# A change to a kernel

A Trainium2 kernel in Tile. Each change is traced through the code before it is run; then its result is given, and at the end why.

## The inputs

From the reference program:

~~~python
kernel_name = 'mk_gps_d4_gnn_r16_3df359'
~~~

The reference program's inputs, by name, type and shape:

~~~text
x: float32 [512, 768]
src: int32 [16384]
dst: int32 [16384]
L0_gnn_W1: float32 [768, 6144]
L0_gnn_a_src1: float32 [8, 768]
L0_gnn_a_dst1: float32 [8, 768]
L0_gnn_b1: float32 [6144]
L0_gnn_W2: float32 [6144, 768]
L0_gnn_a_src2: float32 [1, 768]
L0_gnn_a_dst2: float32 [1, 768]
L0_gnn_b2: float32 [768]
L0_mix_ln1_g: float32 [768]
L0_mix_ln1_b: float32 [768]
L0_mix_qkv_w: float32 [768, 2304]
L0_mix_qkv_b: float32 [2304]
L0_mix_w_orf: float32 [12, 64, 384]
L0_mix_proj_w: float32 [768, 768]
L0_mix_proj_b: float32 [768]
L0_mix_ln2_g: float32 [768]
L0_mix_ln2_b: float32 [768]
L0_mix_fc1_w: float32 [768, 3072]
L0_mix_fc1_b: float32 [3072]
L0_mix_fc2_w: float32 [3072, 768]
L0_mix_fc2_b: float32 [768]
L0_ffn_input_ids: int32 [1, 128]
L0_ffn_gate_w: float32 [768, 8]
L0_ffn_gate_bias: float32 [8]
L0_ffn_w1: float32 [8, 768, 192]
L0_ffn_w2: float32 [8, 192, 768]
L0_ffn_w3: float32 [8, 768, 192]
L0_ffn_w1s: float32 [768, 192]
L0_ffn_w2s: float32 [192, 768]
L0_ffn_w3s: float32 [768, 192]
L1_gnn_W1: float32 [768, 768]
L1_gnn_a_src1: float32 [8, 96]
L1_gnn_a_dst1: float32 [8, 96]
L1_gnn_b1: float32 [768]
L1_gnn_W2: float32 [768, 768]
L1_gnn_a_src2: float32 [1, 768]
L1_gnn_a_dst2: float32 [1, 768]
L1_gnn_b2: float32 [768]
L1_mix_ln_gamma: float32 [768]
L1_mix_ln_beta: float32 [768]
L1_mix_w_qkv: float32 [2304, 768]
L1_mix_w_proj: float32 [768, 768]
L1_mix_b_proj: float32 [768]
L1_ffn_fc1_w: float32 [192, 768]
L1_ffn_fc1_b: float32 [192]
L1_ffn_fc2_w: float32 [768, 192]
L1_ffn_fc2_b: float32 [768]
L1_ffn_gate_pair: float32 [6, 2, 768]
L1_ffn_atom_in_w: float32 [5, 192, 768]
L1_ffn_atom_in_b: float32 [5, 192]
L1_ffn_atom_out_w: float32 [5, 768, 192]
L1_ffn_atom_out_b: float32 [5, 768]
L1_ffn_balance_bias: float32 [6, 2]
L2_gnn_W: float32 [768, 768]
L2_gnn_b: float32 [768]
L2_mix_Wq: float32 [768, 768]
L2_mix_bq: float32 [768]
L2_mix_Wk: float32 [768, 768]
L2_mix_bk: float32 [768]
L2_mix_Wv: float32 [768, 768]
L2_mix_bv: float32 [768]
L2_mix_Wo: float32 [768, 768]
L2_mix_bo: float32 [768]
L2_ffn_shared_gate: float32 [768, 1536]
L2_ffn_shared_up: float32 [768, 1536]
L2_ffn_shared_down: float32 [1536, 768]
L2_ffn_routed_gate: float32 [3, 768, 1536]
L2_ffn_routed_up: float32 [3, 768, 1536]
L2_ffn_routed_down: float32 [3, 1536, 768]
L2_ffn_router_w: float32 [768, 3]
L2_ffn_routing_bias: float32 [3]
L3_gnn_W: float32 [768, 768]
L3_gnn_b: float32 [768]
L3_mix_qkv_w: float32 [768, 2304]
L3_mix_qkv_b: float32 [2304]
L3_mix_proj_w: float32 [768, 768]
L3_mix_proj_b: float32 [768]
L3_mix_fc1_w: float32 [768, 3072]
L3_mix_fc1_b: float32 [3072]
L3_mix_fc2_w: float32 [3072, 768]
L3_mix_fc2_b: float32 [768]
L3_mix_ln1_w: float32 [768]
L3_mix_ln1_b: float32 [768]
L3_mix_ln2_w: float32 [768]
L3_mix_ln2_b: float32 [768]
L3_ffn_router_w: float32 [768, 8]
L3_ffn_w1: float32 [8, 768, 192]
L3_ffn_b1: float32 [8, 192]
L3_ffn_w2: float32 [8, 192, 768]
L3_ffn_b2: float32 [8, 768]
~~~

## The kernel

This version passes the check below. Parts that the changes do not touch are left out, as marked.

~~~python
import math
from contextlib import ExitStack
import concourse.bass as bass
import concourse.tile as tile
from concourse import mybir
from concourse.bass import ts
from concourse.masks import make_identity
from concourse._compat import with_exitstack
FP = mybir.dt.float32
BF = mybir.dt.bfloat16
HF = mybir.dt.float16
I32 = mybir.dt.int32
# ... lines 13 to 15 left out
P = 128
N = 512
D = 768
NT = N // P
KC = D // P
HC = D // 2
# ... lines 22 to 24 left out
HD = 64
BIG = 1.0e30
# ... lines 27 to 48 left out
for _name, _, _, _len, _rows in _COLS:
# ... lines 50 to 85 left out
def kernel_body(ctx: ExitStack, tc: tile.TileContext, a: dict, out: bass.AP):
    nc = tc.nc
    V, S, G, T = nc.vector, nc.scalar, nc.gpsimd, nc.tensor
    PSUM = bass.MemoryType.PSUM
    const = ctx.enter_context(tc.tile_pool(name="const", bufs=1))
    wpool = ctx.enter_context(tc.tile_pool(name="weights", bufs=3))
    bigp = ctx.enter_context(tc.tile_pool(name="big", bufs=6))
    rowp = ctx.enter_context(tc.tile_pool(name="rows", bufs=3))
    small = ctx.enter_context(tc.tile_pool(name="small", bufs=4))
    psp = ctx.enter_context(tc.tile_pool(name="psum", bufs=8, space=PSUM))
    def psum():
        return psp.tile([P, 512], FP, tag="ps", name="ps")
    def token_major(name):
        return bigp.tile([P, NT, D], FP, tag="big", name=name)
    def feature_major(name):
        return bigp.tile([P, KC, N], FP, tag="big", name=name)
    def tiny(*shape, name="tiny"):
        return small.tile([P, *shape], FP, tag=name, name=name)
    def weights(src, p=P):
        k, n = src.shape[0] // p, src.shape[1]
        w = wpool.tile([P, KC * D], FP, tag="w", name="w")
        v = w[:, : k * n].rearrange("p (k n) -> p k n", k=k)
        nc.sync.dma_start(v[:p], src.rearrange("(k p) n -> p k n", p=p))
        return v
    def spread(src, offset, n, parts=P):
        return bass.AP(tensor=src.tensor, offset=src.offset + offset, ap=[[0, parts], [1, n]])
    def row(name):
        r = rowp.tile([P, D], FP, tag="row", name="row")
        nc.sync.dma_start(r, spread(a["rows"], _ROW_AT[name] * D, D))
        return r
# ... lines 116 to 119 left out
    def col(name, i=0, p=P):
        c = _COL_AT[name] + i
        return cols[:p, c : c + 1]
# ... lines 123 to 126 left out
    before = const.tile([P, 8, 8], FP, name="before")
    G.memset(before, 1.0)
    G.affine_select(out=before, in_=before, compare_op=ALU.is_gt, fill=0.0, base=0,
                    pattern=[[1, 8], [-1, 8]], channel_multiplier=0)
    turn = [0]
    def evacuate(dst, src):
        turn[0] ^= 1
        if turn[0]:
            S.copy(dst, src)
        else:
            V.tensor_copy(dst, src)
    def layernorm(src, dst, eps):
        st = tiny(NT, 2, 6, name="ln_st")
        mv = tiny(NT, 2, name="ln_mv")
        for t in range(NT):
            for c in range(2):
                V.bn_stats(st[:, t, c, :], src[:, t, ts(c, HC)])
            V.bn_aggr(mv[:, t, :], st[:, t].rearrange("p a b -> p (a b)"))
        var = tiny(NT, name="ln_var")
        V.tensor_scalar(var, mv[:, :, 1], eps, None, op0=ALU.add)
        rs = tiny(NT, name="ln_rs")
        S.activation(rs, var, AF.Sqrt)
        V.reciprocal(rs, rs)
        nw = tiny(NT, name="ln_nw")
        V.tensor_mul(nw, rs, rs)
        V.tensor_mul(nw, nw, var)
        V.tensor_scalar(nw, nw, -0.5, 1.5, op0=ALU.mult, op1=ALU.add)
        V.tensor_mul(rs, rs, nw)
# ... lines 155 to 163 stand in the diff
            if gain is None:
                evacuate(dst[:, k, :], ps)
# ... lines 166 to 172 stand in the diff
        for k in range(n):
            T.matmul(ps[:width], w[:, k, f : f + width], xT[:, k, :], start=k == 0, stop=k == n - 1)
        return ps[:width]
    def token_product(parts, w_of, use):
        n = len(parts)
        for t in range(NT):
            for c in range(2):
                ps = psum()[:, :HC]
                for k in range(n):
                    T.matmul(ps, parts[k][:, ts(t, P)], w_of(k)[:, ts(c, HC)],
                             start=k == 0, stop=k == n - 1)
                use(t, c, ps)
    def by_chunk(xT):
        return [xT[:, k, :] for k in range(xT.shape[1])]
    def add_to_x(t, c, ps):
        V.tensor_add(x[:, t, ts(c, HC)], x[:, t, ts(c, HC)], ps)
    def add_row_to(dst, r):
        for t in range(NT):
            G.tensor_add(dst[:, t, :], dst[:, t, :], r)
    def row_of(colv, n=P):
        ps = psum()
# ... lines 194 to 209 left out
        w = small.tile([P, KC, e], FP, tag="rt_w", name="rt_w", bufs=2)
        nc.sync.dma_start(w, w_dram.rearrange("(k p) e -> p k e", p=P))
        ps = psum()[:, : NT * e].rearrange("p (t e) -> p t e", t=NT)
# ... lines 213 to 216 left out
    def elu_plus_one(dst, ps, bias, tmp):
        r = tmp.tile([P, N], FP, tag="elu_r", name="elu_r")
        q = tmp.tile([P, N], FP, tag="elu_q", name="elu_q")
        w = ps.shape[0]
        if bias is None:
            V.tensor_scalar(r[:w], ps, 0.0, None, op0=ALU.min)
            S.activation(q[:w], ps, AF.Relu)
        else:
            V.tensor_scalar(r[:w], ps, bias, 0.0, op0=ALU.add, op1=ALU.min)
            S.activation(q[:w], ps, AF.Relu, bias=bias)
        S.activation(r[:w], r[:w], AF.Exp)
        return r[:w], q[:w]
    counts = tc.tile_pool(name="counts", bufs=1, side="right")
# ... lines 230 to 235 stand in the diff
        nc.sync.dma_start(ei[:, 1, :], a["dst"].rearrange("(p j) -> p j", p=P))
        ef = gp.tile([P, 2, EC], FP, name="ef")
        V.tensor_copy(ef, ei)
        nodes = gp.tile([P, N], HF, name="nodes")
        G.iota(nodes, pattern=[[1, N]], base=0, channel_multiplier=0,
               allow_small_or_imprecise_dtypes=True)
        acc = [psum() for _ in range(NT)]
        for j in range(EC):
            oh = op.tile([P, 2, N], BF, name="oh")
            for i in range(2):
                V.tensor_scalar(oh[:, i, :], nodes, ef[:, i, j : j + 1], None, op0=ALU.is_equal)
            for t in range(NT):
                T.matmul(acc[t], oh[:, 1, ts(t, P)], oh[:, 0, :], start=j == 0, stop=j == EC - 1)
# ... lines 249 to 255 stand in the diff
        for t in range(NT):
            V.tensor_tensor_reduce(w[:, t, :], srow, off[:, t, :], 1.0, -3.0e38,
                                   ALU.add, ALU.max, mx[:, t : t + 1])
        V.tensor_add(mx, mx, dst4)
        nm = tiny(NT, name="ga_nm")
        V.scalar_tensor_tensor(nm, mx, 0.2, mx, op0=ALU.mult, op1=ALU.max)
# ... lines 262 to 275 left out
    def by_source(w, gp):
        wT = gp.tile([P, NT, N], FP, tag="edge_wT", name="edge_wT", bufs=2)
        for s in range(NT):
            ps = psum()
            for t in range(NT):
                T.transpose(ps[:, ts(t, P)], w[:, t, ts(s, P)], ident)
            evacuate(wT[:, s, :], ps)
        return wT
    def node_scores(h, r, gp):
        sc = tiny(NT, name="ga_sc")
        junk = gp.tile([P, D], BF, tag="ga_junk", name="ga_junk", bufs=1)
        for t in range(NT):
            V.scalar_tensor_tensor(junk, h[:, t, :], 1.0, r, op0=ALU.mult, op1=ALU.mult,
                                   accum_out=sc[:, t : t + 1])
        return sc
# ... lines 291 to 313 stand in the diff
            tt = pool.tile([P, 3, h, HC], FP, tag="tw", name="tw")
            b11, b12 = w[:, :h, :HC], w[:, :h, HC:]
            b21, b22 = w[:, h:, :HC], w[:, h:, HC:]
            G.tensor_sub(tt[:, 0], b22, b12)
            G.tensor_sub(b12, b12, b11)
            G.tensor_sub(tt[:, 1], b22, b12)
            G.tensor_sub(tt[:, 2], b21, tt[:, 1])
            self.b11, self.b21, self.b22 = b11, b21, b22
            self.t = [None, b12, tt[:, 1], tt[:, 0], tt[:, 2]]
    held = []
    def staged(first, second):
        first()
        if held:
# ... lines 327 to 333 stand in the diff
                if start:
                    banks[name] = psum()[:, :HT]
                for k in range(KC // 2):
                    T.matmul(banks[name], b[:, k, ts(c, P)], a[:, k, :], start=start and k == 0,
# ... lines 338 to 353 stand in the diff
            def second(c=c, run=run, banks=banks):
                run("y", A.a22, B.t[4], False, True)
# ... lines 356 to 363 stand in the diff
                if start:
                    banks[name] = psum()[:, :HC]
# ... lines 366 to 389 stand in the diff
    xn = token_major("xn")
    layernorm(x, xn, 1e-5)
    xnT = transposed(xn, "xnT")
    add_row_to(x, row("g0_b2"))
    with tc.tile_pool(name="gat0", bufs=2) as gp:
        h2 = token_major("h2")
# ... lines 396 to 404 left out
        def project(i, gT):
            w2 = weights(a["L0_gnn_W2"][i * D : (i + 1) * D, :])
            def use(t, c, ps):
                if i == 0:
                    evacuate(h2[:, t, ts(c, HC)], ps)
                else:
                    V.tensor_add(h2[:, t, ts(c, HC)], h2[:, t, ts(c, HC)], ps)
            token_product(by_chunk(gT), lambda k: w2[:, k, :], use)
        for i in range(9):
            if i < 8:
                w1 = weights(a["L0_gnn_W1"][:, i * D : (i + 1) * D])
                h = token_major("h")
                token_product(by_chunk(xnT), lambda k: w1[:, k, :],
                              lambda t, c, ps: evacuate(h[:, t, ts(c, HC)], ps))
                s4 = node_scores(h, row(f"g0_as{i}"), gp)
                d4 = node_scores(h, row(f"g0_ad{i}"), gp)
# ... lines 421 to 481 stand in the diff
            own, other = slice(i * HD, (i + 1) * HD), slice((1 - i) * HD, (2 - i) * HD)
            nc.sync.dma_start(wf_t[own, i::2, :], orf[i])
            G.memset(wf_t[other, i::2, :], -0.5)
        lnm = const.tile([P, 1], FP, name="lnm")
        G.memset(lnm, -0.5 * math.log(M))
        sb = const.tile([P, 2 * KC], FP, name="sb")
        V.tensor_scalar(sb, cols[:, _COL_AT["m0_qk"] : _COL_AT["m0_qk"] + 2 * KC], SCALE, None,
                        op0=ALU.mult)
        def scaled(w, f, part, name):
            ps = feature_product(w, yT, f * P)
            st = pp.tile([P, 2, N], FP, tag=name, name=name)
            bias = col("m0_qk", part * KC + f)
            sbias = sb[:, part * KC + f : part * KC + f + 1]
            for i in range(2):
                own, other = slice(i * HD, (i + 1) * HD), slice((1 - i) * HD, (2 - i) * HD)
                V.tensor_scalar(st[own, i, :], ps[own], bias[own], SCALE, op0=ALU.add, op1=ALU.mult)
# ... lines 498 to 505 stand in the diff
            for i in range(2):
                own, other = slice(i * HD, (i + 1) * HD), slice((1 - i) * HD, (2 - i) * HD)
                hw = wf_t[:, 2 * f + i, :]
                kf = bigp.tile([P, NT, M], FP, tag="big", name="kf")
                for t in range(NT):
                    ps = psum()[:, :M]
# ... lines 512 to 518 left out
                kv = pp.tile([P, MC, P], FP, name="kv")
# ... lines 520 to 525 left out
                V.tensor_copy(kv, ps[:, : MC * P].rearrange("p (m d) -> p m d", m=MC))
                ps = psum()
                for m in range(MC):
                    T.matmul(ps, kv[:, m, :], qf[:, m, :], start=m == 0, stop=m == MC - 1)
                S.copy(num[own], ps[own])
# ... lines 531 to 541 stand in the diff
        nc.sync.dma_start(gb, spread(a["L0_ffn_gate_bias"], 0, E))
        lg = tiny(NT, E, name="lg")
        V.tensor_copy(lg, router(xfT, a["L0_ffn_gate_w"], E))
        ex, u, big, sm = (tiny(NT, E, name=n) for n in ("sp_e", "sp_u", "sp_b", "sp_s"))
        S.activation(ex, lg, AF.Abs)
        S.activation(ex, ex, AF.Exp, scale=-1.0)
        V.tensor_scalar(u, ex, 1.0, None, op0=ALU.add)
# ... lines 549 to 553 left out
        V.tensor_scalar(u, ex, 0.01, None, op0=ALU.is_lt)
# ... lines 555 to 557 left out
        V.tensor_scalar(lg, lg, 0.0, None, op0=ALU.max)
# ... lines 559 to 563 left out
        V.tensor_scalar(sel, sel, 2.0, None, op0=ALU.is_lt)
# ... lines 565 to 571 left out
        ps = psum()
        for t in range(NT):
            T.transpose(ps[:E, ts(t, P)], sc[:, t, :], ident)
        scT = fp.tile([P, N], FP, name="scT", bufs=1)
        V.tensor_copy(scT[:E], ps[:E])
        own8 = fp.tile([E, 2 * D], FP, name="own8", bufs=1)
        G.memset(own8, 1.0)
        G.affine_select(out=own8, in_=own8, compare_op=ALU.is_ge, fill=0.0, base=0,
# ... lines 580 to 611 stand in the diff
                      lambda k: w2b[:, 0, :] if k == 0 else w2[:HD, 2, :], add_to_x)
    xn = token_major("xn")
    layernorm(x, xn, 1e-5)
# ... lines 615 to 621 stand in the diff
                      lambda t, c, ps: evacuate(h[:, t, ts(c, HC)], ps))
        sd = []
        for name in ("g1_as1", "g1_ad1"):
            r = row(name)
            sc = tiny(8, NT, name=name)
            for t in range(NT):
                pr = rowp.tile([P, D], FP, tag="row", name="pr")
                G.tensor_mul(pr, h[:, t, :], r)
                V.tensor_reduce(sc[:, :, t], pr.rearrange("p (h c) -> p h c", h=8), AX.X, ALU.add)
# ... lines 631 to 637 stand in the diff
            elu(gT[i // 4][:HW, i % 4, :], ps, col("g1_b1", i, HW), gp)
        w2 = [weights(a["L1_gnn_W2"][i * 384 : (i + 1) * 384, :], HW) for i in range(2)]
# ... lines 640 to 704 stand in the diff
    with tc.tile_pool(name="ffn1", bufs=1) as fp:
        NCLS, NA, H = 6, 5, 192
        C = NCLS
        w1 = weights(a["L1_ffn_fc1_w"])
        hid = feature_major("hid")
        for f, width in ((0, P), (1, HD)):
# ... lines 711 to 762 left out
        for dst in range(NA):
# ... lines 764 to 771 left out
        ps = psum()[:HW, : 2 * NA * C].rearrange("p (k n) -> p k n", k=2 * NA)
# ... lines 773 to 776 left out
        ps = psum()[:NA, :C]
# ... lines 778 to 789 left out
        w2 = weights(a["L1_ffn_fc2_w"], HD)
# ... lines 791 to 793 left out
        def use(t, c, ps):
            V.tensor_add(po[:, t, ts(c, HC)], ps, r[:, ts(c, HC)])
        token_product([hid[:, 0, :], hid[:HD, 1, :]],
                      lambda k: w2b[:, 0, :] if k == 0 else w2[:HD, 2, :], use)
        V.tensor_copy(po[:C, 0, :], cls)
        for t in range(NT):
# ... lines 800 to 815 stand in the diff
    V.tensor_mul(nw, dinv, dinv)
# ... lines 817 to 846 stand in the diff
        nc.sync.dma_start(rb, spread(a["L2_ffn_routing_bias"], 0, E))
        pr = tiny(NT, E, name="pr")
        V.tensor_add(pr, router(xfT, a["L2_ffn_router_w"], E), rb[:, None, :].to_broadcast([P, NT, E]))
        S.activation(pr, pr, AF.Sigmoid)
        sel = ranks(pr, E)
        V.tensor_scalar(sel, sel, 2.0, None, op0=ALU.is_lt)
        V.tensor_mul(pr, pr, sel)
        tot = tiny(NT, name="tot")
# ... lines 855 to 867 stand in the diff
                h = part(c, i, j)
                if more is not None:
                    V.tensor_add(h, more, ps)
                    ps = h
                S.activation(h, ps, AF.Silu)
            def multiplied(c, i, j, ps, more):
                h = part(c, i, j)
                if more is not None:
                    V.tensor_add(more, more, ps)
                    ps = more
# ... lines 878 to 886 stand in the diff
                xc = x[:, t, ts(j, HC)]
                if e == 0:
                    V.tensor_add(xc, xc, ps)
                else:
                    V.scalar_tensor_tensor(xc, ps, pr[:, t, e - 1 : e], xc, op0=ALU.mult, op1=ALU.add)
            strassen_token(sums, SplitB(weights(down[ts(g, D), :]), fp), add)
        pending = None
        for e in range(E + 1):
            for g in range(2):
                stages = up_part(e, g)
                next(stages)
                if pending:
                    down_part(*pending)
                pending = e, g, next(stages)
        down_part(*pending)
# ... lines 902 to 918 stand in the diff
    with tc.tile_pool(name="ffn3", bufs=1) as fp:
        E, CAP = 8, N // 8
        lg = tiny(NT, E, name="lg")
        mx = tiny(NT, name="mx")
        ps = router(xfT, a["L3_ffn_router_w"], E)
# ... lines 924 to 932 left out
        V.tensor_scalar(mask, mask, 1.0, None, op0=ALU.is_lt)
        upto = fp.tile([P, P], FP, name="upto")
        G.memset(upto, 1.0)
        G.affine_select(out=upto, in_=upto, compare_op=ALU.is_ge, fill=0.0, base=0,
                        pattern=[[1, P]], channel_multiplier=-1)
        ones = fp.tile([P, P], FP, name="ones")
        G.memset(ones, 1.0)
        ps = psum()[:, : NT * E].rearrange("p (t e) -> p t e", t=NT)
# ... lines 941 to 947 left out
        V.tensor_scalar(keep, pos, float(CAP), None, op0=ALU.is_lt)
        V.tensor_mul(keep, keep, mask)
        kept = tiny(NT, name="kept")
        V.tensor_reduce(kept, keep, AX.X, ALU.add)
        V.tensor_mul(gate, gate, kept)
        base = fp.tile([P, E], FP, name="base")
        G.iota(base, pattern=[[CAP, E]], base=1, channel_multiplier=0,
               allow_small_or_imprecise_dtypes=True)
        V.tensor_add(pos, pos, base[:, None, :].to_broadcast([P, NT, E]))
        V.tensor_mul(pos, pos, keep)
        slot = tiny(NT, name="slot")
# ... lines 959 to 961 left out
        G.iota(places, pattern=[[1, N]], base=0, channel_multiplier=0,
               allow_small_or_imprecise_dtypes=True)
        pid = fp.tile([P, NT], FP, name="pid")
        G.iota(pid, pattern=[[P, NT]], base=0, channel_multiplier=1,
               allow_small_or_imprecise_dtypes=True)
# ... lines 967 to 978 left out
        b2 = token_major("b2")
# ... lines 980 to 982 left out
        hid = feature_major("hid")
        for g in range(2):
            w1 = weights(a["L3_ffn_w1"][:, ts(g, D)])
            for f, width, bname in ((0, P, "f3_b1a"), (1, HD, "f3_b1b")):
# ... lines 987 to 991 left out
                for j in range(4):
                    e = 4 * g + j
                    S.activation(hid[:width, f, ts(e, CAP)], ps[:, ts(j, CAP)], AF.Gelu_apprx_tanh,
                                 bias=col(bname, e, width))
        ys = token_major("ys")
# ... lines 997 to 1011 left out
        def use(t, c, ps):
            xc = x[:, t, ts(c, HC)]
            V.scalar_tensor_tensor(xc, ps, gate[:, t : t + 1], xc, op0=ALU.mult, op1=ALU.add)
            if c == 1:
                nc.sync.dma_start(out[ts(t, P), :], x[:, t, :])
# ... lines 1017 to 1045 left out
    for name, src, first, n, rows in _COLS:
# ... lines 1047 to 1050 left out
    b1 = got["L3_ffn_b1"]
# ... lines 1052 to 1076 left out
~~~

## The check

Each version is built for the chip and then run in the instruction-level simulator with its race detector on. The run must end, and the outputs must be finite and agree with the reference within bounds. A version can fail by a data race, a semaphore race, a deadlock, NaN or inf, wrong values, a read of memory that it has not written, or a refusal by the build. The simulator fills memory that was never written with NaN and refuses most reads of bytes that still belong to an earlier tile. Tile gives a tile its slot at its first write; tiles of one tag take their slots in the order in which the code first writes them, while other ready work may be reordered; a deadlock over slots is found when the kernel is built.

## Change 1, to the kernel above

~~~diff
--- before.py
+++ after.py
@@ -155,9 +155,10 @@
         for t in range(NT):
             V.tensor_scalar(dst[:, t, :], src[:, t, :], mv[:, t, 0:1], rs[:, t : t + 1],
                             op0=ALU.subtract, op1=ALU.mult)
-    def transposed(src, name, gain=None, bias=None):
+    def transposed(src, name, gain=None, bias=None, sums=False):
         dst = feature_major(name)
-        for k in range(KC):
+        split = SplitA(dst, V, False) if sums else None
+        for k in (0, 3, 1, 4, 2, 5):
             ps = psum()
             for t in range(NT):
                 T.transpose(ps[:, ts(t, P)], src[:, t, ts(k, P)], ident)
@@ -166,7 +167,9 @@
             else:
                 V.tensor_scalar(dst[:, k, :], ps, col(gain, k), col(bias, k),
                                 op0=ALU.mult, op1=ALU.add)
-        return dst
+            if sums and k >= KC // 2:
+                split.sums(k - KC // 2)
+        return (dst, split) if sums else dst
     def feature_product(w, xT, f, width=P):
         ps = psum()
         n = xT.shape[1]
@@ -230,6 +233,11 @@
     gone = counts.__enter__()
     cnt = gone.tile([P, NT, N], FP, name="cnt")
     off = gone.tile([P, NT, N], BF, name="off")
+    cnt_dram = tc.dram_tile([P, NT, N], FP, name="cnt_dram")
+    def reloaded(pool):
+        c = pool.tile([P, NT, N], FP, name="cnt")
+        nc.sync.dma_start(c, cnt_dram)
+        return c
     with tc.tile_pool(name="graph", bufs=1) as gp, tc.tile_pool(name="onehot", bufs=6) as op:
         ei = gp.tile([P, 2, EC], I32, name="ei")
         nc.sync.dma_start(ei[:, 0, :], a["src"].rearrange("(p j) -> p j", p=P))
@@ -249,7 +257,8 @@
         for t in range(NT):
             S.copy(cnt[:, t, :], acc[t])
             V.tensor_scalar(off[:, t, :], cnt[:, t, :], 0.0, -BIG, op0=ALU.is_equal, op1=ALU.mult)
-    def edge_weights(src4, dst4, gp):
+        nc.sync.dma_start(cnt_dram, cnt)
+    def edge_weights(src4, dst4, gp, cnt, off):
         srow = row_of(src4)
         w = gp.tile([P, NT, N], FP, tag="edge_w", name="edge_w", bufs=1)
         mx = tiny(NT, name="ga_mx")
@@ -291,23 +300,28 @@
     def elu(dst, ps, bias, tmp):
         r, q = elu_plus_one(dst, ps, bias, tmp)
         V.scalar_tensor_tensor(dst, r, -1.0, q, op0=ALU.add, op1=ALU.add)
-    def last_gat(h, as_row, ad_row, gp):
+    def last_gat(h, as_row, ad_row, gp, cnt, off):
         s4, d4 = node_scores(h, row(as_row), gp), node_scores(h, row(ad_row), gp)
-        wT = by_source(edge_weights(s4, d4, gp), gp)
+        wT = by_source(edge_weights(s4, d4, gp, cnt, off), gp)
         token_product(by_chunk(wT), lambda s: h[:, s, :], add_to_x)
     HT = N // 2
     class SplitA:
-        def __init__(self, xT, eng):
-            st = bigp.tile([P, 4, KC // 2, HT], FP, tag="big", name="sx")
+        def __init__(self, xT, eng, ready=True):
             h = KC // 2
-            a11, a12 = xT[:, :h, :HT], xT[:, h:, :HT]
-            a21, a22 = xT[:, :h, HT:], xT[:, h:, HT:]
-            eng.tensor_add(st[:, 0], a21, a22)
-            eng.tensor_sub(st[:, 1], st[:, 0], a11)
-            eng.tensor_sub(st[:, 2], a11, a21)
-            eng.tensor_sub(st[:, 3], a12, st[:, 1])
-            self.a11, self.a12, self.a22 = a11, a12, a22
-            self.s = [None] + [st[:, i] for i in range(4)]
+            self.st = bigp.tile([P, 4, h, HT], FP, tag="big", name="sx")
+            self.eng = eng
+            self.a11, self.a12 = xT[:, :h, :HT], xT[:, h:, :HT]
+            self.a21, self.a22 = xT[:, :h, HT:], xT[:, h:, HT:]
+            self.s = [None] + [self.st[:, i] for i in range(4)]
+            if ready:
+                for k in range(h):
+                    self.sums(k)
+        def sums(self, k):
+            st, eng = self.st[:, :, k, :], self.eng
+            eng.tensor_add(st[:, 0], self.a21[:, k], self.a22[:, k])
+            eng.tensor_sub(st[:, 1], st[:, 0], self.a11[:, k])
+            eng.tensor_sub(st[:, 3], self.a12[:, k], st[:, 1])
+            eng.tensor_sub(st[:, 2], self.a11[:, k], self.a21[:, k])
     class SplitB:
         def __init__(self, w, pool):
             h = KC // 2
@@ -327,7 +341,7 @@
             held.pop()()
         if second:
             held.append(second)
-    def strassen_feature(A, B, use, pool):
+    def strassen_feature(A, B, use, pool, then=None):
         for c in range(KC // 2):
             banks = {}
             def run(name, a, b, start, stop, banks=banks, c=c):
@@ -338,16 +352,16 @@
                              stop=k == KC // 2 - 1, skip_group_check=True)
             def first(c=c, run=run, banks=banks):
                 run("x", A.a11, B.b11, True, False)
-                p1 = pool.tile([P, HT], FP, tag="st_p1", name="st_p1", bufs=3)
+                p1 = pool.tile([P, HC], FP, tag="st_p1", name="st_p1")[:, :HT]
                 S.copy(p1, banks["x"])
                 run("y", A.s[2], B.t[2], True, False)
-                u2 = pool.tile([P, HT], FP, tag="st_u2", name="st_u2", bufs=3)
+                u2 = pool.tile([P, HC], FP, tag="st_u2", name="st_u2")[:, :HT]
                 V.tensor_add(u2, p1, banks["y"])
                 run("z", A.s[1], B.t[1], True, False)
                 run("x", A.a12, B.b21, False, True)
                 use(c, 0, 0, banks["x"], None)
                 run("y", A.s[3], B.t[3], False, False)
-                u3 = pool.tile([P, HT], FP, tag="st_u3", name="st_u3", bufs=3)
+                u3 = pool.tile([P, HC], FP, tag="st_u3", name="st_u3")[:, :HT]
                 V.tensor_add(u3, p1, banks["y"])
                 use(c, 1, 1, banks["z"], u3)
                 banks["p1"], banks["u2"] = p1, u2
@@ -356,8 +370,10 @@
                 use(c, 1, 0, banks["y"], banks["p1"])
                 run("z", A.s[4], B.b22, False, True)
                 use(c, 0, 1, banks["z"], banks["u2"])
+                if then:
+                    then(c)
             staged(first, second)
-    def strassen_token(A, B, add):
+    def strassen_token(A, B, add=None, use=None, pool=None):
         for m in range(2):
             banks = {}
             def run(name, a, b, start, stop, banks=banks, m=m):
@@ -366,24 +382,53 @@
                 for k in range(KC // 2):
                     T.matmul(banks[name], a[:, k, ts(m, P)], b[:, k, :], start=start and k == 0,
                              stop=k == KC // 2 - 1, skip_group_check=True)
-            def first(m=m, run=run, banks=banks):
+            def kept(name, bank, banks=banks):
+                u = pool.tile([P, HC], FP, tag=f"st_{name}", name=f"st_{name}")
+                if name == "p1":
+                    S.copy(u, banks[bank])
+                else:
+                    V.tensor_add(u, banks["p1"], banks[bank])
+                banks[name] = u
+            def first(m=m, run=run, banks=banks, kept=kept):
                 run("x", A.a11, B.b11, True, False)
-                for i, j in ((0, 1), (1, 0), (1, 1)):
-                    add(2 * i + m, j, banks["x"])
+                if add:
+                    for i, j in ((0, 1), (1, 0), (1, 1)):
+                        add(2 * i + m, j, banks["x"])
+                else:
+                    kept("p1", "x")
                 run("y", A.s[2], B.t[2], True, False)
-                add(m, 1, banks["y"])
+                if add:
+                    add(m, 1, banks["y"])
+                else:
+                    kept("u2", "y")
                 run("z", A.s[1], B.t[1], True, False)
-                add(2 + m, 1, banks["z"])
+                if add:
+                    add(2 + m, 1, banks["z"])
                 run("x", A.a12, B.b21, False, True)
-                add(m, 0, banks["x"])
+                if add:
+                    add(m, 0, banks["x"])
+                else:
+                    use(m, 0, banks["x"], None)
                 run("y", A.s[3], B.t[3], False, False)
-                add(2 + m, 1, banks["y"])
+                if add:
+                    add(2 + m, 1, banks["y"])
+                else:
+                    kept("u3", "y")
+                    use(2 + m, 1, banks["z"], banks["u3"])
             def second(m=m, run=run, banks=banks):
                 run("y", A.a22, B.t[4], False, True)
-                add(2 + m, 0, banks["y"])
+                if add:
+                    add(2 + m, 0, banks["y"])
+                else:
+                    use(2 + m, 0, banks["y"], banks["p1"])
                 run("z", A.s[4], B.b22, False, True)
-                add(m, 1, banks["z"])
+                if add:
+                    add(m, 1, banks["z"])
+                else:
+                    use(m, 1, banks["z"], banks["u2"])
             staged(first, second)
+    def add_part(t, j, ps):
+        V.tensor_add(x[:, t, ts(j, HC)], x[:, t, ts(j, HC)], ps)
     def flush():
         if held:
             held.pop()()
@@ -421,61 +466,81 @@
             if done:
                 gT = aggregate(*done)
             if i < 8:
-                ew = edge_weights(s4, d4, gp)
+                ew = edge_weights(s4, d4, gp, cnt, off)
             if done:
                 project(done[0], gT)
             done = (i, h, by_source(ew, gp)) if i < 8 else None
-        last_gat(h2, "g0_as", "g0_ad", gp)
+        last_gat(h2, "g0_as", "g0_ad", gp, cnt, off)
+    counts.__exit__(None, None, None)
     M = 384
     MC = M // P
     SCALE = HD ** (-0.25)
-    def mlp(yT, w1, b1, w2, func):
-        pending = None
-        for g in range(5):
-            if g < 4:
-                wa = weights(w1[:, ts(g, D)])
-                hid = feature_major("hid")
-                for f in range(KC):
-                    ps = feature_product(wa, yT, f * P)
-                    S.activation(hid[:, f, :], ps, func, bias=col(b1, g * KC + f))
-            if pending:
-                gg, hh = pending
-                wb = weights(w2[ts(gg, D), :])
-                token_product(by_chunk(hh), lambda k: wb[:, k, :], add_to_x)
-            pending = (g, hid)
-    def residual_and_mlp(aT, wp, rp, eps, g2, b2, w1, f1, w2, f2, func):
+    def mlp(ys, w1, b1, w2, func):
+        with tc.tile_pool(name="mlp", bufs=2) as fp:
+            pending = None
+            for g in range(5):
+                if g < 4:
+                    hid = feature_major("hid")
+                    sums = SplitA(hid, G, False)
+                    def use(c, i, j, ps, more, hid=hid, g=g):
+                        f = 3 * j + c
+                        h = hid[:, f, ts(i, HT)]
+                        if more is not None:
+                            V.tensor_add(more, more, ps)
+                            ps = more
+                        S.activation(h, ps, func, bias=col(b1, g * KC + f))
+                    strassen_feature(ys, SplitB(weights(w1[:, ts(g, D)]), fp), use, fp, sums.sums)
+                    flush()
+                if pending:
+                    strassen_token(pending[1], SplitB(weights(w2[ts(pending[0], D), :]), fp), add_part)
+                pending = g, sums
+            flush()
+    def residual_and_mlp(As, wp, rp, eps, g2, b2, w1, f1, w2, f2, func, xn, kept):
+        if kept is not None:
+            xn = token_major("xn")
+            nc.sync.dma_start(xn, kept)
         add_row_to(xn, row(rp))
-        wv = weights(wp)
-        def use(t, c, ps):
-            V.tensor_add(xn[:, t, ts(c, HC)], xn[:, t, ts(c, HC)], ps)
-        token_product(by_chunk(aT), lambda k: wv[:, k, :], use)
+        with tc.tile_pool(name="proj", bufs=2) as fp:
+            def add(t, j, ps):
+                V.tensor_add(xn[:, t, ts(j, HC)], xn[:, t, ts(j, HC)], ps)
+            strassen_token(As, SplitB(weights(wp), fp), add)
+            flush()
         y2 = token_major("y2")
         layernorm(xn, y2, eps)
-        y2T = transposed(y2, "y2T", g2, b2)
+        y2T, ys = transposed(y2, "y2T", g2, b2, sums=True)
         for t in range(NT):
             G.tensor_add(x[:, t, :], x[:, t, :], xn[:, t, :])
         add_row_to(x, row(f2))
-        mlp(y2T, w1, f1, w2, func)
-    def values(yT, w, r):
+        mlp(ys, w1, f1, w2, func)
+    def values(As, B, r, pool):
         va = [bigp.tile([P, NT, 3, 3, HD], FP, tag="big", name="va") for _ in range(2)]
         for v in va:
             for t in range(NT):
                 G.memset(v[:, t, :, 1, :], 1.0)
-        def use(t, c, ps):
+        def pairs(v):
+            return v.rearrange("p (j i d) -> p j i d", j=3, i=2)
+        def use(t, c, ps, more):
             dst = va[c][:, t, :, 0:3:2, :]
-            src = ps.rearrange("p (j i d) -> p j i d", j=3, i=2)
-            if r is None:
-                evacuate(dst, src)
+            if more is not None:
+                if r is None:
+                    V.tensor_add(dst, pairs(ps), pairs(more))
+                else:
+                    V.tensor_add(more, more, ps)
+                    G.tensor_add(dst, pairs(more), pairs(r[:, ts(c, HC)]))
+            elif r is None:
+                evacuate(dst, pairs(ps))
             else:
-                V.tensor_add(dst, src, r[:, ts(c, HC)].rearrange("p (j i d) -> p j i d", j=3, i=2))
-        token_product(by_chunk(yT), lambda k: w[:, k, :], use)
+                V.tensor_add(dst, pairs(ps), pairs(r[:, ts(c, HC)]))
+        strassen_token(As, B, use=use, pool=pool)
         return va
+    y = token_major("y")
+    layernorm(xn, y, 1e-5)
+    yT, ys = transposed(y, "yT", "m0_g1", "m0_b1", sums=True)
+    qkv = a["L0_mix_qkv_w"]
+    with tc.tile_pool(name="pv", bufs=2) as vp:
+        va = values(ys, SplitB(weights(qkv[:, 2 * D :]), vp), row("m0_v"), vp)
+        flush()
     with tc.tile_pool(name="performer", bufs=2) as pp:
-        y = token_major("y")
-        layernorm(xn, y, 1e-5)
-        yT = transposed(y, "yT", "m0_g1", "m0_b1")
-        qkv = a["L0_mix_qkv_w"]
-        va = values(yT, weights(qkv[:, 2 * D :]), row("m0_v"))
         wf_t = wpool.tile([P, HEADS, M], FP, tag="w", name="wf")
         orf = a["L0_mix_w_orf"].rearrange("(j i) c m -> i c j m", i=2)
         for i in range(2):
@@ -498,8 +563,9 @@
                 S.activation(st[other, i, :], ps[own], AF.Square, bias=sbias[own], scale=SCALE)
             return st
         aT = feature_major("aT")
+        As = SplitA(aT, V, False)
         wq, wk = weights(qkv[:, :D]), weights(qkv[:, D : 2 * D])
-        for f in range(KC):
+        for f in (0, 3, 1, 4, 2, 5):
             sq, sk = scaled(wq, f, 0, "sq"), scaled(wk, f, 1, "sk")
             num = pp.tile([P, N], FP, name="num")
             den = pp.tile([P, N], FP, name="den")
@@ -531,11 +597,14 @@
                 V.tensor_scalar(den[own], ps[other], 1e-8, None, op0=ALU.add)
             V.reciprocal(den, den)
             V.tensor_mul(aT[:, f, :], num, den)
-    residual_and_mlp(aT, a["L0_mix_proj_w"], "m0_p", 1e-5, "m0_g2", "m0_b2",
-                     a["L0_mix_fc1_w"], "m0_f1", a["L0_mix_fc2_w"], "m0_f2", AF.Gelu_apprx_tanh)
+            if f >= KC // 2:
+                As.sums(f - KC // 2)
+    residual_and_mlp(As, a["L0_mix_proj_w"], "m0_p", 1e-5, "m0_g2", "m0_b2",
+                     a["L0_mix_fc1_w"], "m0_f1", a["L0_mix_fc2_w"], "m0_f2", AF.Gelu_apprx_tanh,
+                     xn, None)
     xf = token_major("xf")
     layernorm(x, xf, 1e-5)
-    xfT = transposed(xf, "xfT")
+    xfT, xs = transposed(xf, "xfT", sums=True)
     with tc.tile_pool(name="ffn0", bufs=2) as fp:
         E = 8
         gb = tiny(E, name="gb")
@@ -580,32 +649,59 @@
                         pattern=[[1, 2 * D]], channel_multiplier=-192)
         G.affine_select(out=own8, in_=own8, compare_op=ALU.is_ge, fill=0.0, base=191,
                         pattern=[[-1, 2 * D]], channel_multiplier=192)
-        def clipped_glu(dst, w1, w3, f, width, base):
+        def clipped_glu(dst, w1, w3, f, width):
             pg = feature_product(w1, xfT, f, width)
-            gm = fp.tile([P, N], FP, name="gm")[:width]
-            V.tensor_scalar(gm, pg, 10.0, None, op0=ALU.min)
-            S.activation(gm, gm, AF.Silu)
+            V.tensor_scalar(dst, pg, 10.0, None, op0=ALU.min)
+            S.activation(dst, dst, AF.Silu)
             pu = feature_product(w3, xfT, f, width)
-            um = fp.tile([P, N], FP, name="um")[:width]
-            V.tensor_scalar(um, pu, -10.0, 10.0, op0=ALU.max, op1=ALU.min)
-            if base is None:
-                G.tensor_mul(dst, gm, um)
-            else:
-                G.tensor_mul(gm, gm, um)
-                pc = psum()
-                T.matmul(pc, own8[:, base + f : base + f + P], scT[:E], start=True, stop=True)
-                V.tensor_mul(dst, gm, pc)
+            for i in range(2):
+                um = fp.tile([P, HT], FP, tag="um", name="um")[:width]
+                V.tensor_scalar(um, pu[:, ts(i, HT)], -10.0, 10.0, op0=ALU.max, op1=ALU.min)
+                G.tensor_mul(dst[:, ts(i, HT)], dst[:, ts(i, HT)], um)
+        def up_part(g):
+            hid = feature_major("hid")
+            sums = SplitA(hid, G, False)
+            def gated(c, i, j, ps, more):
+                h = hid[:, 3 * j + c, ts(i, HT)]
+                if more is not None:
+                    V.tensor_add(h, more, ps)
+                    ps = h
+                V.tensor_scalar(h, ps, 10.0, None, op0=ALU.min)
+                S.activation(h, h, AF.Silu)
+            def multiplied(c, i, j, ps, more):
+                f = 3 * j + c
+                h = hid[:, f, ts(i, HT)]
+                if more is None:
+                    more = fp.tile([P, HT], FP, tag="um", name="um")
+                    V.tensor_scalar(more, ps, -10.0, 10.0, op0=ALU.max, op1=ALU.min)
+                else:
+                    V.tensor_add(more, more, ps)
+                    V.tensor_scalar(more, more, -10.0, 10.0, op0=ALU.max, op1=ALU.min)
+                G.tensor_mul(more, more, h)
+                pc = psum()[:, :HT]
+                T.matmul(pc, own8[:, g * D + f * P : g * D + (f + 1) * P], scT[:E, ts(i, HT)],
+                         start=True, stop=True)
+                V.tensor_mul(h, more, pc)
+            strassen_feature(xs, SplitB(weights(a["L0_ffn_w1"][:, ts(g, D)]), fp), gated, fp)
+            yield
+            strassen_feature(xs, SplitB(weights(a["L0_ffn_w3"][:, ts(g, D)]), fp), multiplied, fp,
+                             sums.sums)
+            flush()
+            yield sums
+        pending = None
         for g in range(2):
-            w1, w3 = weights(a["L0_ffn_w1"][:, ts(g, D)]), weights(a["L0_ffn_w3"][:, ts(g, D)])
-            hid = feature_major("hid")
-            for f in range(KC):
-                clipped_glu(hid[:, f, :], w1, w3, f * P, P, g * D)
-            w2 = weights(a["L0_ffn_w2"][ts(g, D), :])
-            token_product(by_chunk(hid), lambda k: w2[:, k, :], add_to_x)
+            stages = up_part(g)
+            next(stages)
+            if pending:
+                strassen_token(pending[1], SplitB(weights(a["L0_ffn_w2"][ts(pending[0], D), :]), fp),
+                               add_part)
+            pending = g, next(stages)
         w1, w3 = weights(a["L0_ffn_w1s"]), weights(a["L0_ffn_w3s"])
         hid = feature_major("hid")
-        clipped_glu(hid[:, 0, :], w1, w3, 0, P, None)
-        clipped_glu(hid[:HD, 1, :], w1, w3, P, HD, None)
+        clipped_glu(hid[:, 0, :], w1, w3, 0, P)
+        clipped_glu(hid[:HD, 1, :], w1, w3, P, HD)
+        strassen_token(pending[1], SplitB(weights(a["L0_ffn_w2"][D:, :]), fp), add_part)
+        flush()
         w2 = weights(a["L0_ffn_w2s"], HD)
         w2b = weights(a["L0_ffn_w2s"][:P, :])
         token_product([hid[:, 0, :], hid[:HD, 1, :]],
@@ -615,7 +711,11 @@
     xnT = transposed(xn, "xnT")
     add_row_to(x, row("g1_b2"))
     HW = 96
-    with tc.tile_pool(name="gat1", bufs=2) as gp:
+    with tc.tile_pool(name="gat1", bufs=2) as gp, tc.tile_pool(name="counts1", bufs=1) as gp1:
+        cnt = reloaded(gp1)
+        off = gp1.tile([P, NT, N], BF, name="off")
+        for t in range(NT):
+            G.tensor_scalar(off[:, t, :], cnt[:, t, :], 0.0, -BIG, op0=ALU.is_equal, op1=ALU.mult)
         w1 = weights(a["L1_gnn_W1"])
         h = token_major("h")
         token_product(by_chunk(xnT), lambda k: w1[:, k, :],
@@ -631,7 +731,7 @@
             sd.append(sc)
         gT = [bigp.tile([P, 4, N], FP, tag="big", name="gT1") for _ in range(2)]
         for i in range(8):
-            wT = by_source(edge_weights(sd[0][:, i, :], sd[1][:, i, :], gp), gp)
+            wT = by_source(edge_weights(sd[0][:, i, :], sd[1][:, i, :], gp, cnt, off), gp)
             ps = psum()[:HW]
             for s in range(NT):
                 T.matmul(ps, h[:, s, ts(i, HW)], wT[:, s, :], start=s == 0, stop=s == NT - 1)
@@ -640,65 +740,84 @@
         h2 = token_major("h2")
         token_product([gT[i // 4][:HW, i % 4, :] for i in range(8)], lambda k: w2[k // 4][:HW, k % 4, :],
                       lambda t, c, ps: evacuate(h2[:, t, ts(c, HC)], ps))
-        last_gat(h2, "g1_as", "g1_ad", gp)
-    def linear_attention(yT, wq, wk, wv, bq, bk, bv, eps, pool):
-        w = weights(wk)
+        last_gat(h2, "g1_as", "g1_ad", gp, cnt, off)
+    def linear_attention(As, wq, wk, wv, bq, bk, bv, eps):
         kt = token_major("k")
-        rk = row(bk) if bk else None
-        def use(t, c, ps):
-            kc = kt[:, t, ts(c, HC)]
-            m = pool.tile([P, HC], FP, tag="k_m", name="k_m")
-            if rk is None:
+        qT = feature_major("qT")
+        with tc.tile_pool(name="qkv", bufs=2) as pool:
+            rk = row(bk) if bk else None
+            def use_k(t, c, ps, more):
+                kc = kt[:, t, ts(c, HC)]
+                m = pool.tile([P, HC], FP, tag="k_m", name="k_m")
+                if more is not None:
+                    V.tensor_add(kc, more, ps)
+                    if rk is not None:
+                        G.tensor_add(kc, kc, rk[:, ts(c, HC)])
+                    ps = kc
+                elif rk is not None:
+                    V.tensor_add(kc, ps, rk[:, ts(c, HC)])
+                    ps = kc
                 V.tensor_scalar(m, ps, 0.0, None, op0=ALU.min)
                 S.activation(m, m, AF.Exp)
                 V.scalar_tensor_tensor(kc, ps, 0.0, m, op0=ALU.max, op1=ALU.add)
-            else:
-                V.tensor_add(kc, ps, rk[:, ts(c, HC)])
-                V.tensor_scalar(m, kc, 0.0, None, op0=ALU.min)
-                S.activation(m, m, AF.Exp)
-                V.scalar_tensor_tensor(kc, kc, 0.0, m, op0=ALU.max, op1=ALU.add)
-        token_product(by_chunk(yT), lambda k: w[:, k, :], use)
-        wvt = weights(wv)
-        va = values(yT, wvt, row(bv) if bv else None)
-        wqt = weights(wq)
-        qT = feature_major("qT")
-        for f in range(KC):
-            ps = feature_product(wqt, yT, f * P)
-            r, q = elu_plus_one(None, ps, col(bq, f) if bq else None, pool)
-            G.tensor_add(qT[:, f, :], r, q)
+            strassen_token(As, SplitB(weights(wk), pool), use=use_k, pool=pool)
+            va = values(As, SplitB(weights(wv), pool), row(bv) if bv else None, pool)
+            def use_q(c, i, j, ps, more):
+                f = 3 * j + c
+                h = qT[:, f, ts(i, HT)]
+                bias = col(bq, f) if bq else None
+                r = pool.tile([P, HC], FP, tag="k_m", name="k_m")[:, :HT]
+                if more is not None:
+                    V.tensor_add(more, more, ps)
+                    ps = more
+                if bias is None:
+                    V.tensor_scalar(r, ps, 0.0, None, op0=ALU.min)
+                    S.activation(h, ps, AF.Relu)
+                else:
+                    V.tensor_scalar(r, ps, bias, 0.0, op0=ALU.add, op1=ALU.min)
+                    S.activation(h, ps, AF.Relu, bias=bias)
+                S.activation(r, r, AF.Exp)
+                G.tensor_add(h, h, r)
+            strassen_feature(As, SplitB(weights(wq), pool), use_q, pool)
+            flush()
         aT = feature_major("aT")
-        for f in range(KC):
-            ps = psum()[:, : 3 * HD]
-            for t in range(NT):
-                T.matmul(ps, kt[:, t, ts(f, P)], va[f // 3][:, t, f % 3].rearrange("p a d -> p (a d)"),
-                         start=t == 0, stop=t == NT - 1)
-            kv = pool.tile([P, 2, P], FP, tag="kv", name="kv")
-            G.memset(kv, 0.0)
-            V.tensor_copy(kv[:HD, :, :HD], ps[:HD, : 2 * HD].rearrange("p (a d) -> p a d", a=2))
-            V.tensor_copy(kv[HD:, 0, HD:], ps[HD:, 2 * HD :])
-            V.tensor_copy(kv[HD:, 1, HD:], ps[HD:, HD : 2 * HD])
-            pd = psum()
-            T.matmul(pd, kv[:, 1, :], qT[:, f, :], start=True, stop=True)
-            pn = psum()
-            T.matmul(pn, kv[:, 0, :], qT[:, f, :], start=True, stop=True)
-            z = pool.tile([P, N], FP, tag="z", name="z")
-            if eps:
-                V.tensor_scalar(z, pd, eps, None, op0=ALU.add)
-                V.reciprocal(z, z)
-            else:
-                V.reciprocal(z, pd)
-            V.tensor_mul(aT[:, f, :], pn, z)
-        return aT
-    with tc.tile_pool(name="mix1", bufs=2) as pool:
-        y = token_major("y")
-        layernorm(xn, y, 1e-5)
-        yT = transposed(y, "yT", "m1_g", "m1_b")
-        qkv = a["L1_mix_w_qkv"]
-        aT = linear_attention(yT, qkv[:, :D], qkv[:, D : 2 * D], qkv[:, 2 * D :],
-                              None, None, None, 1e-6, pool)
-        add_row_to(x, row("m1_p"))
-        w = weights(a["L1_mix_w_proj"])
-        token_product(by_chunk(aT), lambda k: w[:, k, :], add_to_x)
+        sums = SplitA(aT, V, False)
+        with tc.tile_pool(name="heads", bufs=2) as pool:
+            for f in (0, 3, 1, 4, 2, 5):
+                ps = psum()[:, : 3 * HD]
+                for t in range(NT):
+                    T.matmul(ps, kt[:, t, ts(f, P)], va[f // 3][:, t, f % 3].rearrange("p a d -> p (a d)"),
+                             start=t == 0, stop=t == NT - 1)
+                kv = pool.tile([P, 2, P], FP, tag="kv", name="kv")
+                G.memset(kv, 0.0)
+                V.tensor_copy(kv[:HD, :, :HD], ps[:HD, : 2 * HD].rearrange("p (a d) -> p a d", a=2))
+                V.tensor_copy(kv[HD:, 0, HD:], ps[HD:, 2 * HD :])
+                V.tensor_copy(kv[HD:, 1, HD:], ps[HD:, HD : 2 * HD])
+                pd = psum()
+                T.matmul(pd, kv[:, 1, :], qT[:, f, :], start=True, stop=True)
+                pn = psum()
+                T.matmul(pn, kv[:, 0, :], qT[:, f, :], start=True, stop=True)
+                z = pool.tile([P, N], FP, tag="z", name="z")
+                if eps:
+                    V.tensor_scalar(z, pd, eps, None, op0=ALU.add)
+                    V.reciprocal(z, z)
+                else:
+                    V.reciprocal(z, pd)
+                V.tensor_mul(aT[:, f, :], pn, z)
+                if f >= KC // 2:
+                    sums.sums(f - KC // 2)
+        return sums
+    def project_onto_x(As, w, r):
+        add_row_to(x, row(r))
+        with tc.tile_pool(name="proj", bufs=2) as fp:
+            strassen_token(As, SplitB(weights(w), fp), add_part)
+            flush()
+    y = token_major("y")
+    layernorm(xn, y, 1e-5)
+    _, ys = transposed(y, "yT", "m1_g", "m1_b", sums=True)
+    qkv = a["L1_mix_w_qkv"]
+    As = linear_attention(ys, qkv[:, :D], qkv[:, D : 2 * D], qkv[:, 2 * D :], None, None, None, 1e-6)
+    project_onto_x(As, a["L1_mix_w_proj"], "m1_p")
     xf = token_major("xf")
     layernorm(x, xf, 1e-5)
     xfT = transposed(xf, "xfT")
@@ -800,16 +919,19 @@
             G.tensor_add(x[:, t, :], x[:, t, :], po[:, t, :])
     late = ctx.enter_context(tc.tile_pool(name="late", bufs=1))
     cntT = late.tile([P, NT, N], FP, name="cntT")
+    deg = late.tile([P, NT], FP, name="deg")
+    dinv = late.tile([P, NT], FP, name="dinv")
+    counts = tc.tile_pool(name="counts2", bufs=1)
+    cnt = reloaded(counts.__enter__())
     for s in range(NT):
         ps = psum()
         for t in range(NT):
             T.transpose(ps[:, ts(t, P)], cnt[:, t, ts(s, P)], ident)
         S.copy(cntT[:, s, :], ps)
         V.tensor_add(cntT[:, s, ts(s, P)], cntT[:, s, ts(s, P)], ident)
-    deg = late.tile([P, NT], FP, name="deg")
     V.tensor_reduce(deg, cnt, AX.X, ALU.add)
     V.tensor_scalar(deg, deg, 1.0, None, op0=ALU.add)
-    dinv = late.tile([P, NT], FP, name="dinv")
+    counts.__exit__(None, None, None)
     S.activation(dinv, deg, AF.Sqrt)
     V.reciprocal(dinv, dinv)
     nw = tiny(NT, name="ln_nw")
@@ -817,30 +939,30 @@
     V.tensor_mul(nw, nw, deg)
     V.tensor_scalar(nw, nw, -0.5, 1.5, op0=ALU.mult, op1=ALU.add)
     V.tensor_mul(dinv, dinv, nw)
-    counts.__exit__(None, None, None)
-    def gcn(xT, w, r):
+    def gcn(As, w, r):
         add_row_to(x, row(r))
-        wv = weights(w)
         h = token_major("h")
-        token_product(by_chunk(xT), lambda k: wv[:, k, :],
-                      lambda t, c, ps: S.mul(h[:, t, ts(c, HC)], ps, dinv[:, t : t + 1]))
+        with tc.tile_pool(name="gcn", bufs=2) as fp:
+            def scaled(t, c, ps, more):
+                if more is not None:
+                    V.tensor_add(more, more, ps)
+                    ps = more
+                S.mul(h[:, t, ts(c, HC)], ps, dinv[:, t : t + 1])
+            strassen_token(As, SplitB(weights(w), fp), use=scaled, pool=fp)
+            flush()
         def use(t, c, ps):
             xc = x[:, t, ts(c, HC)]
             V.scalar_tensor_tensor(xc, ps, dinv[:, t : t + 1], xc, op0=ALU.mult, op1=ALU.add)
         token_product(by_chunk(cntT), lambda s: h[:, s, :], use)
     xn = token_major("xn")
     layernorm(x, xn, 1e-5)
-    xnT = transposed(xn, "xnT")
-    gcn(xnT, a["L2_gnn_W"], "g2_b")
-    with tc.tile_pool(name="mix2", bufs=2) as pool:
-        aT = linear_attention(xnT, a["L2_mix_Wq"], a["L2_mix_Wk"], a["L2_mix_Wv"],
-                              "m2_q", "m2_k", "m2_v", None, pool)
-        add_row_to(x, row("m2_p"))
-        w = weights(a["L2_mix_Wo"])
-        token_product(by_chunk(aT), lambda k: w[:, k, :], add_to_x)
+    _, xs = transposed(xn, "xnT", sums=True)
+    gcn(xs, a["L2_gnn_W"], "g2_b")
+    As = linear_attention(xs, a["L2_mix_Wq"], a["L2_mix_Wk"], a["L2_mix_Wv"], "m2_q", "m2_k", "m2_v", None)
+    project_onto_x(As, a["L2_mix_Wo"], "m2_p")
     xf = token_major("xf")
     layernorm(x, xf, 1e-5)
-    xfT = transposed(xf, "xfT")
+    xfT, xs = transposed(xf, "xfT", sums=True)
     with tc.tile_pool(name="ffn2", bufs=2) as fp:
         E = 3
         rb = tiny(E, name="rb")
@@ -855,13 +977,13 @@
         V.tensor_reduce(tot, pr, AX.X, ALU.add)
         V.reciprocal(tot, tot)
         V.tensor_mul(pr, pr, tot[:, :, None].to_broadcast([P, NT, E]))
-        xs = SplitA(xfT, V)
         def up_part(e, g):
             if e == 0:
                 gate, up = a["L2_ffn_shared_gate"], a["L2_ffn_shared_up"]
             else:
                 gate, up = a["L2_ffn_routed_gate"][e - 1], a["L2_ffn_routed_up"][e - 1]
             hid = feature_major("hid")
+            sums = SplitA(hid, G, False)
             def part(c, i, j):
                 return hid[:, 3 * j + c, ts(i, HT)]
             def gated(c, i, j, ps, more):
@@ -878,9 +1000,9 @@
                 V.tensor_mul(h, h, ps)
             strassen_feature(xs, SplitB(weights(gate[:, ts(g, D)]), fp), gated, fp)
             yield
-            strassen_feature(xs, SplitB(weights(up[:, ts(g, D)]), fp), multiplied, fp)
+            strassen_feature(xs, SplitB(weights(up[:, ts(g, D)]), fp), multiplied, fp, sums.sums)
             flush()
-            yield SplitA(hid, G)
+            yield sums
         def down_part(e, g, sums):
             down = a["L2_ffn_shared_down"] if e == 0 else a["L2_ffn_routed_down"][e - 1]
             def add(t, j, ps):
@@ -902,17 +1024,17 @@
         flush()
     xn = token_major("xn")
     layernorm(x, xn, 1e-5)
-    xnT = transposed(xn, "xnT")
-    gcn(xnT, a["L3_gnn_W"], "g3_b")
-    with tc.tile_pool(name="mix3", bufs=2) as pool:
-        y = token_major("y")
-        layernorm(xn, y, 1e-8)
-        yT = transposed(y, "yT", "m3_g1", "m3_b1")
-        qkv = a["L3_mix_qkv_w"]
-        aT = linear_attention(yT, qkv[:, :D], qkv[:, D : 2 * D], qkv[:, 2 * D :],
-                              "m3_q", "m3_k", "m3_v", None, pool)
-    residual_and_mlp(aT, a["L3_mix_proj_w"], "m3_p", 1e-8, "m3_g2", "m3_b2",
-                     a["L3_mix_fc1_w"], "m3_f1", a["L3_mix_fc2_w"], "m3_f2", AF.Gelu)
+    kept = tc.dram_tile([P, NT, D], FP, name="kept_xn")
+    nc.sync.dma_start(kept, xn)
+    _, xs = transposed(xn, "xnT", sums=True)
+    gcn(xs, a["L3_gnn_W"], "g3_b")
+    y = token_major("y")
+    layernorm(xn, y, 1e-8)
+    _, ys = transposed(y, "yT", "m3_g1", "m3_b1", sums=True)
+    qkv = a["L3_mix_qkv_w"]
+    As = linear_attention(ys, qkv[:, :D], qkv[:, D : 2 * D], qkv[:, 2 * D :], "m3_q", "m3_k", "m3_v", None)
+    residual_and_mlp(As, a["L3_mix_proj_w"], "m3_p", 1e-8, "m3_g2", "m3_b2",
+                     a["L3_mix_fc1_w"], "m3_f1", a["L3_mix_fc2_w"], "m3_f2", AF.Gelu, None, kept)
     xf = token_major("xf")
     layernorm(x, xf, 1e-5)
     xfT = transposed(xf, "xfT")
~~~

### Trace

1. Hunks in order.
 - `transposed`: optional `SplitA(dst, V, False)`, order (0,3,1,4,2,5), a second "big" tile.
 - `cnt_dram`, `reloaded`: a DRAM copy of `cnt`, 8 KiB per partition. `edge_weights` and `last_gat` take `cnt, off`.
 - `SplitA`: sums per k, tile `sx` of tag "big".
 - `strassen_feature` and `strassen_token`: `then`, `use`, `pool`, tags st_p1, st_u2, st_u3.
 - `counts.__exit__` moves to after gat0.
 - `mlp`, `residual_and_mlp`, `values`: Strassen forms, pools "mlp", "proj", "pv".
 - Performer: `As = SplitA(aT, V, False)` beside `aT`, new order of f.
 - ffn0: `up_part` with `gated` and `multiplied`, half-width `um`.
 - gat1: `cnt` and `off` rebuilt. `linear_attention`: pools "qkv", "heads".
 - `late`/`counts2`, `gcn`, ffn2 sums, `kept_xn` in DRAM for layer 3.

2. Slot size. `feature_major` is 6·512·4 = 12288 B. `sx` is 4·3·256·4 = 12288 B. `va` is 4·3·3·64·4 = 9216 B. The "big" slot stays 12288 B, and `bufs=6` is not touched.

3. `SplitA.sums(k)`: does it read unwritten halves? `sums(0)` runs after k=3, reading `a21[:, 0]`, `a22[:, 0]`, `a11[:, 0]` (chunk 0) and `a12[:, 0]` (chunk 3). Order (0,3,1,4,2,5) has written both; `sums(2)` follows k=5 after k=2. S1=a21+a22, S2=S1−a11, S4=a12−S2, S3=a11−a21, the same formulas as before. The index `st[:, 3]` reads `st[:, 1]`, which is written two lines earlier. Sound.

4. `then(c)` in `strassen_feature`: after `second` of c, outputs (c,0,0), (c,1,1), (c,1,0), (c,0,1) are all issued. With f = 3j+c, chunks c and 3+c are complete in both halves. `sums.sums(c)` therefore reads written data.

5. `strassen_token` with `use`: p1 = a11·b11. The y bank holds s2·t2, so u2 = p1+y. Then y accumulates s3·t3, so u3 = p1+y, and `use(2+m, 1, z, u3)` adds s1·t1. Second: y adds a22·t4, plus p1 gives… is that meant to be u3 plus a22·t4? The bank already holds s2t2+s3t3+a22t4, so p1+bank is correct. z holds s1t1+s4b22, plus u2 is correct. p1 is read by u2, u3 and then last, so overwriting `more` in place there is harmless. Closures bind `kept`, `banks` and `m` by default arguments.

6. `x` bank: a11·b11, then `run("x", A.a12, B.b21, False, True)` accumulates onto it after the copy into p1. The has_written bits remain set, and reads do not alter them, as the Trainium skill's PSUM page says. Fine.

7. PSUM: `first` takes x, y, z, so two iterations in flight make six of eight banks. `multiplied` takes one more for `pc`: seven. It fits.

8. `Value` operands: `G.tensor_add(dst, pairs(more), pairs(r...))` reads SBUF only. In `use_q`, `G.tensor_add(h, h, r)` is SBUF. In ffn0 `G.tensor_mul(more, more, h)` is SBUF, and `pc` goes through V. GpSimd never touches PSUM.

9. "big" slots before the performer. Live after gat0: `xn` (passed later as `residual_and_mlp(..., xn, None)`). `y` makes 2, `yT` 3, `ys.st` 4. `y` dies after the transposes. `va` adds two: `xn, yT, st, va0, va1` = 5. After `flush()` the `ys.st` readers are finished: `xn, yT, va0, va1` = 4.

10. Performer, f=0. `scaled(...)` uses `yT`. `kf = bigp.tile([P, NT, M], FP, tag="big", name="kf")` makes 5, once per i; two in flight make 6 at most. `V.tensor_mul(aT[:, 0, :], num, den)` first writes `aT`; once a kf is released: `xn, yT, va0, va1, aT` = 5. f=3: kf makes 6, and is released. Then `if f >= KC // 2: As.sums(0)` first writes `As.st`: `xn, yT, va0, va1, aT, As.st` = 6, no slot free.

11. f=1: the next `kf` asks for a seventh slot. Can any of the six be released without it?
 - `yT`: `feature_product(w, yT, f * P)` for f=4, 2, 5 still reads it. Those write `sq`/`sk` in `pp` with bufs=2, whose turns depend on earlier f finishing, and that needs kf.
 - `va0`, `va1`: chunks f=1, 2 use `va[0]` and f=4, 5 use `va[1]`. The reading line is left out, but `va` has no other consumer, and the value product per head lies behind kf.
 - `aT`: written up to f=5 and read by `strassen_token(As, ...)`.
 - `As.st`: written at f=4, 5 and read in the same product.
 - `xn`: written by `add_row_to(xn, row(rp))` and accumulated in `add`, which depends on `As`; it is then read by `y2` and the addition into x.
 Every release lies after kf's own work. The old code had `xn, yT, va0, va1, aT, kf` = 6, exactly full, with no `As.st`.

12. Could reordering help? First writes of one tag follow code order, and `As.st` precedes the f=1 `kf`. Even with `As.st` delayed, the code order would hold kf behind it. So there is no escape, and the slot cycle holds on every schedule.

13. Other "big" counts. `mlp`: y2T, ys.st, and two (hid, sums) pairs = 6. ffn0: xfT, xs.st, and two pairs = 6. `linear_attention`: yT, st, kt, va0, va1, qT = 6; heads: kt, va0, va1, qT, aT, sums = 6. Layer 3 spills `xn` to `kept`, which keeps it at 6 there. Layer 0 has no such spill: `None` is passed.

14. `counts.__exit__` after gat0: later readers of `cnt` go through `reloaded`, whose DRAM source is written by `nc.sync.dma_start(cnt_dram, cnt)`. Tile orders tracked tiles, so no race shows. The total SBUF sum cannot be formed, because `const` and parts of the pools are left out.

15. Weighing: arithmetic, operand legality and data order close. The seventh live "big" tile of the performer is certain on any schedule and is met at build. Forecast: a slot deadlock found by the build, at `kf` for f=1.

Verdict before the run: it deadlocks (chance of passing: 6 in 100).

### Result

The version deadlocked.

~~~text
DeadlockException: Deadlock detected!
Tile rt_w_13706 (needed by I-13707, InstDMACopy from kernel.py::214) is waiting for a slot of tag 'rt_w' (without tag= or offset=, a tile's tag is its name) of pool 'small' (bufs=2); all of that tag's slots are held by rt_w_5441, rt_w_9209.
Tile w_4369 (needed by I-4370, InstDMACopy from kernel.py::108) is waiting for a slot of tag 'w' (without tag= or offset=, a tile's tag is its name) of pool 'weights' (bufs=3); all of that tag's slots are held by w_3647, w_3649, wf_3636.
Tile kf_3913 (needed by I-3916, InstActivation from kernel.py::579) is waiting for a slot of tag 'big' of pool 'big' (bufs=6); all of that tag's slots are held by aT_3645, sx_3646, va_3548, va_3549, xn_1020, yT_3486.
If the tiles on a line above must be live at the same time, raise bufs= for their tag or give some of them another tag.
  line 1195, in kernel: with tile.TileContext(nc) as tc:
~~~

## Trying a fix

Steps 10 and 11 found it: kf_3913 is that seventh tile, while aT_3645, sx_3646 (`As.st`), va_3548, va_3549, xn_1020 and yT_3486 hold all six "big" slots. Only xn_1020 goes unread through the performer, so its slot must be freed, as layer 3 does with `kept_xn`.

~~~diff
--- before.py
+++ after.py
@@ -536,4 +536,6 @@
     y = token_major("y")
     layernorm(xn, y, 1e-5)
+    kept = tc.dram_tile([P, NT, D], FP, name="kept_xn0")
+    nc.sync.dma_start(kept, xn)
     yT, ys = transposed(y, "yT", "m0_g1", "m0_b1", sums=True)
     qkv = a["L0_mix_qkv_w"]
@@ -602,5 +604,5 @@
     residual_and_mlp(As, a["L0_mix_proj_w"], "m0_p", 1e-5, "m0_g2", "m0_b2",
                      a["L0_mix_fc1_w"], "m0_f1", a["L0_mix_fc2_w"], "m0_f2", AF.Gelu_apprx_tanh,
-                     xn, None)
+                     None, kept)
     xf = token_major("xf")
     layernorm(x, xf, 1e-5)
~~~

The performer then peaks at yT, va0, va1, aT, As.st and one kf: six slots, and no SBUF is added. The reload is first written after As.st, when yT and va can go. Risks: `mlp` writes hid of g+1 before the held second half frees hid of g-1, which needs reordering; and value bounds downstream have not been tested yet. A pass is more likely than not. Chance of passing: 77 in 100.

The patched version passed the check.

The run shows that six slots are enough for the performer and that the outputs stay within bounds; the patched version was not run on a chip. The patch cures the fault. It gives up keeping `xn` on chip in layer 0, adding a store and a reload, and keeps the whole change. The cause's "so its slot must be freed" is too strong: writing `As.st` only after the loop would also leave `kf` a slot.

## Why change 1 failed

A tile that is already written keeps its slot until its last use, however long it lies unread; a loop that must write a new tile of the same tag needs a slot that no work behind that write has to free. The error message reports such a state: "all of that tag's slots are held". Before the change the performer held five such tiles from the first write of `aT` on, and the sixth slot was left to `kf`. The change fills that slot with `As.st` after f=3, before the `kf` of f=1.

On a chip. The build stops while the instructions are being ordered, so no program exists and nothing reaches a chip.

The trace in hindsight. Steps 10 and 11 decided it.

Step 3 is false twice. It puts `a22[:, 0]` in "(chunk 0)", but `xT[:, h:, HT:]` makes it chunk 3. It says `st[:, 1]` is "written two lines earlier", but that is the line directly above. Neither changes its finding, since chunks 0 and 3 are both written by then.

Step 11 rested on left-out lines for the readers of `va`; the message shows both tiles still held. On `yT` its reason goes too far for f=4: with `bufs=2` the turns for its `sq` and `sk` are those of f=3, which is finished when `As.sums(0)` runs. f=2 and f=5 wait behind the blocked `kf`, so `yT` stays held all the same.

Step 13 undercounts `mlp`. In code order the next `hid` is first written while both earlier pairs, `y2T` and `ys.st` hold all six slots, because the last part of `strassen_token` is still in `held`. That is a wait and not a deadlock: the held work needs no new "big" tile and frees the older pair. The patched version builds with `bufs=6`.

Step 14 left the SBUF total open; the pass settles that it fits.

To carry over. When a change adds a tile to a tag or makes one live longer, list every live tile of that tag at the new tile's first write and at each later request for a slot of that tag, and see whether one of them can be freed without work that waits for that request. A tile carried across the loop for a later addition counts too.
